# A change to a kernel

A Trainium2 kernel in raw Bass. Each change is traced through the code before it is run; then its result is given, and at the end why.

## The inputs

From the reference program:

~~~python
kernel_name = 'mk_adj_preln_d4_adj_r2_6878c0'
~~~

The reference program's inputs, by name, type and shape:

~~~text
x: float32 [128, 128, 128]
adj: float32 [128, 128, 128]
nodemask: float32 [128, 128]
L0_gnn_weight: float32 [256, 128]
L0_gnn_bias: float32 [128]
L1_gnn_weight: float32 [5, 128, 128]
L1_gnn_w_ih: float32 [384, 128]
L1_gnn_w_hh: float32 [384, 128]
L1_gnn_b_ih: float32 [384]
L1_gnn_b_hh: float32 [384]
L2_gnn_gamma: float32 [128]
L2_gnn_beta: float32 [128]
L2_gnn_W_self: float32 [128, 128]
L2_gnn_W_neigh: float32 [128, 128]
L3_gnn_eps: float32 [1]
L3_gnn_W1: float32 [128, 256]
L3_gnn_b1: float32 [256]
L3_gnn_W2: float32 [256, 128]
L3_gnn_b2: float32 [128]
~~~

## The kernel

This version passes the check below. Parts that the changes do not touch are left out, as marked.

~~~python
from contextlib import ExitStack
import concourse.bass as bass
from concourse import mybir
from concourse.alu_op_type import AluOpType as ALU
F32 = mybir.dt.float32
F16 = mybir.dt.float16
I32 = mybir.dt.int32
ACT = mybir.ActivationFunctionType
AX = mybir.AxisListType.X
P = 128
GRAPHS = 128
GB = 4
RING = 4
NG = GRAPHS // GB
W = GB * P
# ... lines 16 to 26 left out
NQ = NG // SLOTS
def after(eng, sem, value):
    if not (isinstance(value, int) and value <= 0):
        eng.wait_ge(sem, value)
def staggered(eng, stages):
    head = max(lag for lag, _ in stages) + RING
    head += -head % RING
    def plain(t):
        for lag, stage in stages:
            if 0 <= t - lag < NG:
                stage((t - lag) // RING, (t - lag) % RING)
    for t in range(head):
        plain(t)
    with eng.Fori(0, (NG - head) // RING) as i:
        for u in range(RING):
            for lag, stage in stages:
                k = head + u - lag
                stage(i + k // RING, k % RING)
    for t in range(NG, NG + head - RING):
        plain(t)
def dma_count(q, b, back):
    return (b - back) % RING, 16 * (q + (b - back) // RING + 1)
def cols(tile, g, j=None):
    return tile[:, bass.ds(g * W, W)] if j is None else tile[:, bass.ds(g * W + j * P, P)]
def graphs(ap):
    return ap.rearrange("p (b d) -> p b d", b=GB)
def prepare(nc, c):
    with ExitStack() as ctx:
        sb = lambda name, shape, dt=F32: ctx.enter_context(nc.sbuf_tensor(name, shape, dt))
# ... lines 56 to 65 left out
        fold = [ctx.enter_context(nc.psum_tensor(f"fold{l}", [P, W], F32)) for l in range(LAYERS)]
# ... lines 67 to 71 left out
        def _(sp):
            for dst, src in ((msgT[:], c["msgT_in"].rearrange("l k c -> k l c")), (ihT[:], c["ihT_in"]),
                             (wide[:, LAYERS, :], c["hhT_in"]), (bih[:], c["bih_in"]), (bhh[:], c["bhh_in"]),
                             (c["mask"][:], c["mask_in"])):
                sp.dma_start(dst, src).then_inc(loaded, 16)
        @block.gpsimd
        def _(pool):
            nc.gpsimd.memset(c["ident"][:], 0.0).then_inc(ident0, 1)
            pool.wait_ge(ident0, 1)
            nc.gpsimd.affine_select(out=c["ident"][:], in_=c["ident"][:], compare_op=ALU.not_equal, fill=1.0,
                                    base=0, pattern=[[-1, P]], channel_multiplier=1).then_inc(ident_ok, 1)
            pool.wait_ge(extremes, 2)
            nc.gpsimd.partition_all_reduce(ext_all[:], ext[:], P,
                                           bass.bass_isa.ReduceOp.absmax).then_inc(spread, 1)
# ... lines 86 to 92 left out
        def _(dve):
            count = [0]
            def linked(ins):
                count[0] += 1
                ins.then_inc(link, 1)
                dve.wait_ge(link, count[0])
            nc.vector.memset(c["minus_half"][:], -0.5)
            nc.vector.memset(c["ones"][:], 1.0)
# ... lines 101 to 115 left out
            nc.vector.tensor_scalar(c["gscale"][:], top[:, 0:1], 1.0 / (SW * SH), None, ALU.mult)
            nc.vector.tensor_scalar(c["bhn"][:], bhh[:, 2:3], wscale[:], SH, ALU.mult, ALU.mult)
            nc.vector.tensor_tensor(c["brz"][:], bih[:, 0:2], bhh[:, 0:2], ALU.add)
            nc.vector.tensor_copy(c["bin"][:], bih[:, 2:3])
            hi, lo = (c[n][:].rearrange("p l e -> p (l e)") for n in ("w_hi", "w_lo"))
            linked(nc.vector.tensor_scalar(hi, flat, wscale[:], None, ALU.mult))
            nc.vector.scalar_tensor_tensor(lo, flat, wscale[:], hi, ALU.mult, ALU.subtract).then_inc(done, 1)
            dve.wait_ge(done, 1)
def statistics(nc, dve, x_of, stats, stats_done, mv, moments_done, var, var_ready, nth):
    def raw():
        for j in range(GB):
            last = nc.vector.bn_stats(stats[:, j, :], x_of(j))
        last.then_inc(stats_done, 1)
    def moments():
        dve.wait_ge(stats_done, nth)
        nc.vector.nop(nofuse=True)
        for j in range(GB):
            last = nc.vector.bn_aggr(mv[:, j, :], stats[:, j, :])
        last.then_inc(moments_done, 1)
    def variance():
        dve.wait_ge(moments_done, nth)
        nc.vector.tensor_scalar(var, mv[:, :, 1], LN_EPS, None, ALU.add).then_inc(var_ready, 1)
    return raw, moments, variance
def per_node(ap):
    return ap.to_broadcast([P, GB, P])
def layer0(nc, c):
    x, adjT, pattern, sums = c["x"], c["adjT"], c["pattern"], c["sums"]
    with ExitStack() as ctx:
        sb = lambda name, shape, dt=F32: ctx.enter_context(nc.sbuf_tensor(name, shape, dt))
        sem = lambda name: ctx.enter_context(nc.semaphore(name))
        ring = lambda name, n, shape, dt=F32: [sb(f"l0_{name}{b}", shape, dt) for b in range(n)]
        ps = lambda name, shape: ctx.enter_context(nc.psum_tensor(name, shape, F32))
# ... lines 148 to 157 stand in the diff
        var = ring("var", 2, [P, GB])
        rstd = ring("rstd", RING, [P, GB])
# ... lines 160 to 177 stand in the diff
            sp.dma_start(wcat[:], c["l0_w_in"].rearrange("(t k) o -> k t o", t=2)).then_inc(w_loaded, 16)
            sp.dma_start(bias[:], c["l0_b_in"].rearrange("p (b d) -> p b d", b=GB)).then_inc(w_loaded, 16)
            def load(q, b):
                g = RING * q + b
                after(sp, stats_done, g - 3)
# ... lines 183 to 189 stand in the diff
                  .then_inc(adj_loaded[b], 16)
            def keep(q, b):
                g = RING * q + b
# ... lines 193 to 199 stand in the diff
        def _(pool):
            def centre(q, b):
                g = RING * q + b
# ... lines 203 to 216 stand in the diff
                g = RING * q + b
                return statistics(nc, dve, lambda j: cols(x, g, j), stats[b % 2], stats_done, mv[b % 2],
                                  moments_done, var[b % 2][:], var_ready, g + 1)
            def raw(q, b):
                g = RING * q + b
                dve.wait_ge(x_loaded[b], dma_count(q, b, 0)[1])
                after(dve, centred, g - 1)
                of(q, b)[0]()
            def binary(q, b):
                g = RING * q + b
# ... lines 227 to 233 stand in the diff
                  .then_inc(row_done, 1)
            def inverse(q, b):
                dve.wait_ge(row_done, RING * q + b + 1)
# ... lines 237 to 247 stand in the diff
            def close(q, b):
                g = RING * q + b
# ... lines 250 to 257 stand in the diff
            def scale(q, b):
                g = RING * q + b
# ... lines 260 to 266 stand in the diff
                g = RING * q + b
                act.wait_ge(rows_turned, g + 1)
                after(act, first_done, g - 1)
                nc.scalar.activation(hT[b % 2][:], psH[:], ACT.Relu).then_inc(hT_done, 1)
                act.wait_ge(adj_turned, g + 1)
                after(act, second_done, g - 1)
                before, count = dma_count(q, b, 2)
                after(act, kept[before], count)
                nc.scalar.activation(aT[b % 2][:], psA[:], ACT.Copy).then_inc(aT_done, 1)
            def products(q, b):
# ... lines 277 to 290 stand in the diff
                g = RING * q + b
                pe.wait_ge(adj_loaded[b], dma_count(q, b, 0)[1])
                after(pe, aT_done, g)
                for j in range(GB):
                    last = nc.tensor.transpose(psA[:, j, :], adj[b][:, j, :], c["ident"][:])
                last.then_inc(adj_turned, 1)
# ... lines 297 to 304 stand in the diff
                after(pe, own_done, g - 1)
                for j in range(GB):
# ... lines 307 to 329 stand in the diff
    with ExitStack() as ctx:
        sb = lambda name, shape, dt=F32: ctx.enter_context(nc.sbuf_tensor(name, shape, dt))
        sem = lambda name: ctx.enter_context(nc.semaphore(name))
        ps = lambda name: ctx.enter_context(nc.psum_tensor(name, [P, W], F32))
        state = [sb(f"state{j}", [P, W]) for j in range(SLOTS)]
        state_hi = [sb(f"state_hi{j}", [P, W], F16) for j in range(SLOTS)]
        state_lo = [sb(f"state_lo{j}", [P, W], F16) for j in range(SLOTS)]
        node_hi = [sb(f"node_hi{b}", [P, W], F16) for b in range(2)]
        node_lo = [sb(f"node_lo{b}", [P, W], F16) for b in range(2)]
        agg_hi = [sb(f"agg_hi{b}", [P, W], F16) for b in range(2)]
        agg_lo = [sb(f"agg_lo{b}", [P, W], F16) for b in range(2)]
        cand = [sb(f"cand{b}", [P, W]) for b in range(2)]
        zgate = [sb(f"zgate{b}", [P, W]) for b in range(2)]
        diff = sb("diff", [P, W])
        rows = sb("rows", [P, W])
        stats = sb("l1_stats", [P, GB, 6])
        mv = sb("l1_mv", [P, GB, 2])
        var = sb("l1_var", [P, GB])
        rstd = sb("l1_rstd", [P, GB])
        psT = [ps(f"psT{b}") for b in range(2)]
        psQ = [ps(f"psQ{b}") for b in range(2)]
        psR, psZ, psI, psH = ps("psR"), ps("psZ"), ps("psI"), ps("psHn")
        (r_ready, z_ready, i_ready, h_ready, r_done, z_done, reset_done, pre_done, n_done, diff_done,
         gated, state_new) = (sem(n) for n in (
             "r_ready z_ready i_ready h_ready r_done z_done reset_done pre_done n_done diff_done "
             "gated state_new").split())
        (turned, node_hi_done, node_ready, agg_ready, agg_hi_done, agg_split, state_hi_done,
         state_ready) = (sem(n) for n in (
             "turned node_hi_done node_ready agg_ready agg_hi_done agg_split state_hi_done state_ready").split())
        (stats_done, moments_done, var_ready, rstd_ready, centred, rows_ready, out_turned, out_done) = (
            sem("l1_" + n) for n in (
                "stats_done moments_done var_ready rstd_ready centred rows_ready out_turned out_done").split())
        no_sum_done, sums_safe, roots_done = sem("no_sum_done"), sem("sums_safe"), sem("roots_done")
        block = ctx.enter_context(nc.Block())
        def place(q, k):
# ... lines 365 to 367 left out
            busy = not isinstance(group, int) or 0 <= group < NG
            return busy, since % QUAD < SLOTS, group, since % QUAD // SLOTS
        def steps_before(q, k):
            if isinstance(q, int):
# ... lines 372 to 381 left out
        def enters(q, k, by):
            busy, new, group, _ = place(q, k + by)
            return busy and new, group
        @block.tensor
        def _(pe):
            def gate(bank, gate_at, layer, hi, lo, start, stop):
                w_at = bass.ts(gate_at, P)
# ... lines 389 to 391 left out
            def turn(bank, src):
                for j in range(GB):
                    last = nc.tensor.transpose(bank[:, bass.ts(j, P)], src[:, bass.ts(j, P)], c["ident"][:])
                return last
            def transposes(q, k):
                busy, new, group, _ = place(q, k)
                b = k % 2
                if new:
                    left = group - SLOTS
                    if not (isinstance(left, int) and left < 0):
# ... lines 402 to 404 left out
                        turn(psT[b], state[k % SLOTS]).then_inc(out_turned, 1)
                    if busy:
                        pe.wait_ge(rows_ready, group + 1)
                        after(pe, node_ready, steps_before(q, k))
                        turn(psT[1 - b], rows).then_inc(turned, 1)
                elif busy:
# ... lines 411 to 414 left out
                    if past == 1 or isinstance(q, int):
                        pe.wait_ge(state_hi_done, steps_before(q, k - past + 1))
                    if past == 2 or isinstance(q, int):
                        after(pe, out_done, started - SLOTS + 1)
                    turn(psT[b], state[k % SLOTS]).then_inc(turned, 1)
            def aggregate(q, k):
                busy, _, group, _ = place(q, k)
                if not busy:
# ... lines 423 to 426 left out
                for j in range(GB):
                    at = bass.ts(j, P)
                    nc.tensor.matmul(psQ[b][:, at], node_hi[b][:, at], cols(pattern, group, j),
                                     start=True, stop=False)
                    last = nc.tensor.matmul(psQ[b][:, at], node_lo[b][:, at], cols(pattern, group, j),
                                            start=False, stop=True)
                last.then_inc(agg_ready, 1)
            def step(q, k):
                busy, _, _, layer = place(q, k)
                slot, b = k % SLOTS, k % 2
                before, this = steps_before(q, k), steps_before(q, k + 1)
                hi, lo = state_hi[slot][:], state_lo[slot][:]
                if busy:
                    pe.wait_ge(state_ready, this)
# ... lines 441 to 443 left out
                    gate(psH, N_, LAYERS, hi, lo, True, True).then_inc(h_ready, 1)
# ... lines 445 to 447 left out
                if busy:
                    pe.wait_ge(agg_split, this)
                    gate(psR, R_, layer, agg_hi[b][:], agg_lo[b][:], False, True).then_inc(r_ready, 1)
                    after(pe, pre_done, before)
                    gate(psI, N_, layer, agg_hi[b][:], agg_lo[b][:], True, True).then_inc(i_ready, 1)
                aggregate(q, k + 1)
                if busy:
# ... lines 455 to 459 left out
        def _(act):
            def node_high(q, k):
                busy, new, group, _ = place(q, k)
                if not busy:
# ... lines 464 to 467 left out
                else:
                    act.wait_ge(turned, steps_before(q, k + 1))
                after(act, agg_ready, steps_before(q, k - 1))
                nc.scalar.activation(node_hi[b][:], rows[:] if new else psT[b][:], ACT.Copy, scale=SH)\
                  .then_inc(node_hi_done, 1)
            def first_state(q, k):
                if enters(q, k, 0)[0]:
                    slot, b = k % SLOTS, k % 2
                    act.wait_ge(turned, steps_before(q, k + 1))
                    nc.scalar.activation(state[slot][:], psT[1 - b][:], ACT.Copy)
                    nc.scalar.activation(state_hi[slot][:], psT[1 - b][:], ACT.Copy, scale=SH)\
                      .then_inc(state_hi_done, 1)
            def aggregate_hi(q, k):
                if place(q, k)[0]:
                    b = k % 2
                    act.wait_ge(agg_ready, steps_before(q, k + 1))
                    after(act, z_ready, steps_before(q, k - 1))
                    nc.scalar.activation(agg_hi[b][:], psQ[b][:], ACT.Copy).then_inc(agg_hi_done, 1)
            def step(q, k):
                busy = place(q, k)[0]
                b = k % 2
                before, this = steps_before(q, k), steps_before(q, k + 1)
                node_high(q, k + 2)
                if busy:
                    act.wait_ge(r_ready, this)
                    after(act, state_new, steps_before(q, k - 1))
                    nc.scalar.activation(cand[b][:], psR[:], ACT.Sigmoid, bias=c["brz"][:, 0:1],
                                         scale=c["gscale"][:]).then_inc(r_done, 1)
                aggregate_hi(q, k + 1)
                if busy:
                    act.wait_ge(z_ready, this)
# ... lines 499 to 508 stand in the diff
                    act.wait_ge(state_new, before)
# ... lines 510 to 515 stand in the diff
            aggregate_hi(0, 0)
            quads(act, step)
        @block.gpsimd
        def _(pool):
            def root(group):
                pool.wait_ge(var_ready, group + 1)
                after(pool, rows_ready, group)
                nc.gpsimd.tensor_tensor(rstd[:], var[:], c["minus_half"][:], ALU.pow).then_inc(rstd_ready, 1)
            def centre(q, k, group):
                last_start = steps_before(q, k - STAGGER + 1)
                after(pool, turned, last_start)
                after(pool, node_ready, last_start)
                nc.gpsimd.tensor_tensor(graphs(rows[:]), graphs(cols(x, group)), per_node(mv[:, :, 0:1]),
                                        ALU.subtract).then_inc(centred, 1)
            def root_of_sums(q, part):
                at = sums[:, bass.ds(q * 2 * GB * SLOTS + part * GB, GB)]
                nc.gpsimd.tensor_tensor(at, at, c["minus_half"][:], ALU.pow).then_inc(roots_done, 1)
            def step(q, k):
                busy = place(q, k)[0]
                slot, b = k % SLOTS, k % 2
                before, this = steps_before(q, k), steps_before(q, k + 1)
                if busy:
                    pool.wait_ge(n_done, this)
                    after(pool, state_new, before)
                    nc.gpsimd.tensor_tensor(diff[:], state[slot][:], cand[b][:], ALU.subtract)\
                      .then_inc(diff_done, 1)
                    pool.wait_ge(diff_done, this)
                    pool.wait_ge(z_done, this)
                    nc.gpsimd.tensor_tensor(diff[:], diff[:], zgate[b][:], ALU.mult).then_inc(gated, 1)
                if enters(q, k, ROOT_AHEAD)[0]:
                    root(enters(q, k, ROOT_AHEAD)[1])
                if enters(q, k, CENTRE_AHEAD)[0]:
                    centre(q, k + CENTRE_AHEAD, enters(q, k, CENTRE_AHEAD)[1])
                if k % STAGGER in (1, 2) and k < QUAD:
                    root_of_sums(q, 2 * (k // STAGGER) + k % STAGGER - 1)
            for j in range(2):
                root(j)
                centre(0, STAGGER * j, j)
# ... lines 554 to 557 left out
        def _(dve):
            def of(group):
                return statistics(nc, dve, lambda j: cols(x, group, j), stats, stats_done, mv,
                                  moments_done, var[:], var_ready, group + 1)
            def raw(group):
                after(dve, moments_done, group)
                of(group)[0]()
            def moments(group):
                after(dve, centred, group)
                raw_, moments_, variance_ = of(group)
# ... lines 568 to 570 left out
            def make_rows(group):
                dve.wait_ge(centred, group + 1)
                dve.wait_ge(rstd_ready, group + 1)
                for j in range(GB):
                    last = nc.vector.tensor_scalar(rows[:, bass.ts(j, P)], rows[:, bass.ts(j, P)],
                                                   rstd[:, j:j + 1], 0.0, ALU.mult, ALU.max)
                last.then_inc(rows_ready, 1)
            def node_low(q, k):
                busy, new, _, _ = place(q, k)
                if busy:
# ... lines 581 to 585 left out
                slot = k % SLOTS
                dve.wait_ge(state_hi_done, steps_before(q, k + 1))
                nc.vector.scalar_tensor_tensor(state_lo[slot][:], state[slot][:], SH, state_hi[slot][:],
                                               ALU.mult, ALU.subtract).then_inc(state_ready, 1)
            def aggregate_low(q, k):
                if place(q, k)[0]:
                    b = k % 2
                    dve.wait_ge(agg_hi_done, steps_before(q, k + 1))
                    nc.vector.tensor_tensor(agg_lo[b][:], psQ[b][:], agg_hi[b][:], ALU.subtract)\
                       .then_inc(agg_split, 1)
            def leave(group, b):
                dve.wait_ge(out_turned, group + 1)
                for j in range(GB):
                    last = nc.vector.scalar_tensor_tensor(
                        cols(x, group, j), psT[b][:, bass.ts(j, P)],
                        c["mask"][:, bass.ds(group * GB + j, 1)], cols(x, group, j), ALU.mult, ALU.add)
                last.then_inc(out_done, 1)
            def update(q, k):
                if place(q, k)[0]:
                    dve.wait_ge(gated, steps_before(q, k + 1))
                    nc.vector.tensor_tensor(state[k % SLOTS][:], cand[k % 2][:], diff[:], ALU.add)\
                      .then_inc(state_new, 1)
            def step(q, k):
                busy = place(q, k)[0]
                b = k % 2
                this = steps_before(q, k + 1)
                node_low(q, k + 2)
                if busy:
                    dve.wait_ge(r_done, this)
                    dve.wait_ge(h_ready, this)
# ... lines 616 to 626 stand in the diff
                busy3, new3, _, _ = place(q, k + 3)
                if busy3 and not new3:
                    state_low(q, k + 3)
                if new2 and not (isinstance(group2, int) and group2 < SLOTS):
                    leave(group2 - SLOTS, b)
                for by, prepare_group in ((RAW_AHEAD, raw), (MOMENTS_AHEAD, moments), (ROWS_AHEAD, make_rows)):
                    if enters(q, k, by)[0]:
                        prepare_group(enters(q, k, by)[1])
            nc.vector.tensor_scalar(no_sum[:], sums[:], 0.0, None, ALU.is_equal).then_inc(no_sum_done, 1)
            raw(0)
            moments(0)
            dve.wait_ge(no_sum_done, 1)
            nc.vector.tensor_tensor(sums[:], sums[:], no_sum[:], ALU.add).then_inc(sums_safe, 1)
            make_rows(0)
            raw(1)
            moments(1)
            node_low(0, 0)
            state_low(0, 0)
            aggregate_low(0, 0)
            quads(dve, step)
            dve.wait_ge(out_done, NG)
def layer2(nc, c):
    x, adjT, sums = c["x"], c["adjT"], c["sums"]
    with ExitStack() as ctx:
        sb = lambda name, shape, dt=F32: ctx.enter_context(nc.sbuf_tensor(name, shape, dt))
        sem = lambda name: ctx.enter_context(nc.semaphore(name))
        ring = lambda name, n, shape, dt=F32: [sb(f"l2_{name}{b}", shape, dt) for b in range(n)]
        ps = lambda name, shape: ctx.enter_context(nc.psum_tensor(name, shape, F32))
        wcat = sb("l2_wcat", [P, 2, P])
        gb = sb("l2_gb", [P, 2])
        has_sum = sb("l2_has_sum", [P, NG * 2 * GB])
        rows = ring("rows", RING, [P, GB, P])
        xn = ring("xn", 2, [P, GB, P])
        aS = ring("aS", 2, [P, GB, P])
        xnT = ring("xnT", 2, [P, GB, P])
        u = ring("u", 2, [P, GB, P])
        own = ring("own", RING, [P, GB, P])
        pre = ring("pre", RING, [P, GB, P])
        soft = ring("soft", RING, [P, GB, P])
        stats = ring("stats", 2, [P, GB, 6])
        mv = ring("mv", 2, [P, GB, 2])
        var = ring("var", 2, [P, GB])
        rstd = ring("rstd", RING, [P, GB])
        stats2 = ring("stats2", 2, [P, GB, 6])
        mv2 = ring("mv2", RING, [P, GB, 2])
        var2 = ring("var2", 2, [P, GB])
        rstd2 = ring("rstd2", RING, [P, GB])
        psX = [ps(f"l2_psX{b}", [P, GB, P]) for b in range(2)]
        ps1 = [ps(f"l2_ps1{b}", [P, GB, 2 * P]) for b in range(2)]
        ps2 = [ps(f"l2_ps2{b}", [P, GB, P]) for b in range(2)]
        (w_loaded, w_link, w_ready, stats_done, moments_done, var_ready, rstd_ready, centred, rows_ready,
         stats2_done, moments2_done, var2_ready, rstd2_ready, xn_ready, aS_ready, xn_turned, xnT_done,
         first_done, u_done, own_done, second_done, pre_done, abs_done, exp_done, log_done, soft_done,
         x_done) = (
            sem("l2_" + n) for n in (
                "w_loaded w_link w_ready stats_done moments_done var_ready rstd_ready centred rows_ready "
                "stats2_done moments2_done var2_ready rstd2_ready xn_ready aS_ready xn_turned xnT_done "
                "first_done u_done own_done second_done pre_done abs_done exp_done log_done soft_done "
                "x_done").split())
        block = ctx.enter_context(nc.Block())
        @block.sync
        def _(sp):
            sp.dma_start(wcat[:, 0, :], c["l2_ws_in"]).then_inc(w_loaded, 16)
            sp.dma_start(wcat[:, 1, :], c["l2_wn_in"]).then_inc(w_loaded, 16)
            sp.dma_start(gb[:], c["l2_gb_in"]).then_inc(w_loaded, 16)
        @block.gpsimd
        def _(pool):
            def centre(q, b):
# ... lines 695 to 699 left out
                nc.gpsimd.tensor_tensor(rows[b][:], graphs(cols(x, g)), per_node(mv[b % 2][:, :, 0:1]),
# ... lines 701 to 706 left out
            def scale_adj(q, b):
                g = RING * q + b
                after(pool, second_done, g - 1)
                inner = sums[:, bass.ds(g * 2 * GB, GB)].rearrange("p (j o) -> p j o", o=1)
                nc.gpsimd.tensor_tensor(aS[b % 2][:], graphs(cols(adjT, g)), per_node(inner), ALU.mult)\
                  .then_inc(aS_ready, 1)
            def add(q, b):
                g = RING * q + b
                pool.wait_ge(soft_done, g + 1)
                nc.gpsimd.tensor_tensor(graphs(cols(x, g)), graphs(cols(x, g)), soft[b][:], ALU.add)\
                  .then_inc(x_done, 1)
            pool.wait_ge(w_ready, 1)
            staggered(pool, [(8, add), (3, scale_adj), (0, centre), (1, root2)])
            pool.wait_ge(x_done, NG)
        @block.vector
        def _(dve):
            def of_x(q, b):
                g = RING * q + b
                return statistics(nc, dve, lambda j: cols(x, g, j), stats[b % 2], stats_done, mv[b % 2],
# ... lines 726 to 729 left out
            def raw(q, b):
# ... lines 731 to 745 left out
            def outer(q, b):
                g = RING * q + b
                dve.wait_ge(second_done, g + 1)
                dve.wait_ge(own_done, g + 1)
                for j in range(GB):
                    last = nc.vector.scalar_tensor_tensor(pre[b][:, j, :], ps2[b % 2][:, j, :],
                                                          sums[:, bass.ds(g * 2 * GB + GB + j, 1)],
                                                          own[b][:, j, :], ALU.mult, ALU.add)
                last.then_inc(pre_done, 1)
            def finish(q, b):
# ... lines 756 to 758 left out
                nc.vector.scalar_tensor_tensor(flat(soft[b]), flat(pre[b]), 0.0, flat(soft[b]),
# ... lines 760 to 764 left out
            nc.vector.tensor_tensor(sums[:], sums[:], has_sum[:], ALU.mult).then_inc(w_link, 1)
            dve.wait_ge(w_link, 2)
            outer_part = sums[:].rearrange("p (g t j) -> p g t j", t=2, j=GB)[:, :, 1, :]
            nc.vector.tensor_scalar(outer_part, outer_part, -1.0, None, ALU.mult).then_inc(w_ready, 1)
            dve.wait_ge(w_ready, 1)
            staggered(dve, [(7, finish), (0, raw), (2, norm), (0, lambda q, b: of_x(q, b)[1]()), (5, outer),
# ... lines 771 to 773 left out
        def _(act):
            def scale(q, b):
# ... lines 776 to 778 left out
                for j in range(GB):
                    last = nc.scalar.activation(rows[b][:, j, :], rows[b][:, j, :], ACT.Relu,
                                                scale=rstd[b][:, j:j + 1])
                last.then_inc(rows_ready, 1)
            def turned(q, b):
                g = RING * q + b
                act.wait_ge(xn_turned, g + 1)
                after(act, first_done, g - 1)
                nc.scalar.activation(xnT[b % 2][:], psX[b % 2][:], ACT.Identity, bias=gb[:, 1:2],
                                     scale=gb[:, 0:1]).then_inc(xnT_done, 1)
            def products(q, b):
                g = RING * q + b
                act.wait_ge(first_done, g + 1)
                after(act, second_done, g - 1)
                nc.scalar.activation(u[b % 2][:], ps1[b % 2][:, :, P:2 * P], ACT.Copy).then_inc(u_done, 1)
                after(act, pre_done, g - 3)
                nc.scalar.activation(own[b][:], ps1[b % 2][:, :, 0:P], ACT.Copy).then_inc(own_done, 1)
            def magnitude(q, b):
                g = RING * q + b
                act.wait_ge(pre_done, g + 1)
                after(act, x_done, g - 3)
                nc.scalar.activation(soft[b][:], pre[b][:], ACT.Abs).then_inc(abs_done, 1)
            def exponential(q, b):
                act.wait_ge(abs_done, RING * q + b + 1)
                nc.scalar.activation(soft[b][:], soft[b][:], ACT.Exp, scale=-1.0).then_inc(exp_done, 1)
            def logarithm(q, b):
                act.wait_ge(exp_done, RING * q + b + 1)
                nc.scalar.activation(soft[b][:], soft[b][:], ACT.Ln, bias=1.0).then_inc(log_done, 1)
            nc.scalar.preload_act_table_set("natural_log_exp_and_others")
            act.wait_ge(w_loaded, 48)
            staggered(act, [(6, magnitude), (1, scale), (6, exponential), (3, products), (6, logarithm),
                            (2, turned)])
        @block.tensor
        def _(pe):
            def turn(q, b):
# ... lines 814 to 816 left out
                for j in range(GB):
                    last = nc.tensor.transpose(psX[b % 2][:, j, :], xn[b % 2][:, j, :], c["ident"][:])
                last.then_inc(xn_turned, 1)
            def first(q, b):
                g = RING * q + b
                pe.wait_ge(xnT_done, g + 1)
                after(pe, own_done, g - 1)
                for j in range(GB):
                    last = nc.tensor.matmul(ps1[b % 2][:, j, :], xnT[b % 2][:, j, :],
                                            wcat[:].rearrange("k t o -> k (t o)"), start=True, stop=True)
                last.then_inc(first_done, 1)
            def second(q, b):
                g = RING * q + b
                pe.wait_ge(u_done, g + 1)
                pe.wait_ge(aS_ready, g + 1)
                after(pe, pre_done, g - 1)
                for j in range(GB):
                    last = nc.tensor.matmul(ps2[b % 2][:, j, :], aS[b % 2][:, j, :], u[b % 2][:, j, :],
                                            start=True, stop=True)
                last.then_inc(second_done, 1)
            pe.wait_ge(w_ready, 1)
            staggered(pe, [(4, second), (3, first), (2, turn)])
def layer3(nc, c):
    x, adjT = c["x"], c["adjT"]
    HID = 2
    with ExitStack() as ctx:
        sb = lambda name, shape, dt=F32: ctx.enter_context(nc.sbuf_tensor(name, shape, dt))
        sem = lambda name: ctx.enter_context(nc.semaphore(name))
        ring = lambda name, n, shape, dt=F32: [sb(f"l3_{name}{b}", shape, dt) for b in range(n)]
        ps = lambda name, shape: ctx.enter_context(nc.psum_tensor(name, shape, F32))
# ... lines 847 to 852 left out
        rows = ring("rows", RING, [P, GB, P])
        aI = ring("aI", RING, [P, GB, P])
        gT = ring("gT", 2, [P, W])
        hid = ring("hid", 2, [P, HID, W])
        out = ring("out", RING, [P, GB, P])
        stats = ring("stats", 2, [P, GB, 6])
        mv = ring("mv", RING, [P, GB, 2])
        var = ring("var", 2, [P, GB])
        rstd = ring("rstd", RING, [P, GB])
        psG = [ps(f"l3_psG{b}", [P, W]) for b in range(2)]
        psA = [ps(f"l3_psA{b}", [P, HID, W]) for b in range(2)]
        psO = [ps(f"l3_psO{b}", [P, GB, P]) for b in range(2)]
        stored = [sem(f"l3_stored{b}") for b in range(RING)]
        (w_loaded, eps_ready, loop_ready, stats_done, moments_done, var_ready, rstd_ready, normed, rows_ready,
         aI_ready, mixed, gT_done, hidden, hid_done, projected, summed, out_ready) = (
            sem("l3_" + n) for n in (
                "w_loaded eps_ready loop_ready stats_done moments_done var_ready rstd_ready normed rows_ready "
                "aI_ready mixed gT_done hidden hid_done projected summed out_ready").split())
        block = ctx.enter_context(nc.Block())
        @block.sync
        def _(sp):
            for dst, src in ((w1[:], c["l3_w1_in"].rearrange("k (t o) -> k t o", t=HID)),
# ... lines 875 to 877 left out
                sp.dma_start(dst, src).then_inc(w_loaded, 16)
            def store(q, b):
                g = RING * q + b
                sp.wait_ge(out_ready, g + 1)
                sp.dma_start(c["out"][bass.ts(g, GB)].rearrange("b n d -> n b d"), out[b][:])\
                  .then_inc(stored[b], 16)
            staggered(sp, [(0, store)])
            for b in range(RING):
                sp.wait_ge(stored[b], 16 * NG // RING)
        @block.gpsimd
        def _(pool):
# ... lines 889 to 893 left out
            def loops(q, b):
                g = RING * q + b
                after(pool, mixed, g - 3)
                nc.gpsimd.tensor_tensor(aI[b][:], graphs(cols(adjT, g)), self_loop[:], ALU.add)\
                  .then_inc(aI_ready, 1)
            def bias(q, b):
# ... lines 900 to 903 left out
            staggered(pool, [(7, bias), (0, root), (1, loops)])
        @block.vector
        def _(dve):
            def of_x(q, b):
                g = RING * q + b
                return statistics(nc, dve, lambda j: cols(x, g, j), stats[b % 2], stats_done, mv[b],
                                  moments_done, var[b % 2][:], var_ready, g + 1)
            def raw(q, b):
                after(dve, rstd_ready, RING * q + b - 1)
                of_x(q, b)[0]()
            def norm(q, b):
# ... lines 915 to 917 left out
                for j in range(GB):
                    last = nc.vector.tensor_scalar(rows[b][:, j, :], cols(x, g, j), mv[b][:, j, 0:1],
# ... lines 920 to 924 left out
            def finish(q, b):
                g = RING * q + b
                dve.wait_ge(projected, g + 1)
                before, count = dma_count(q, b, RING)
                after(dve, stored[before], count)
                nc.vector.tensor_tensor(out[b][:], psO[b % 2][:], graphs(cols(x, g)), ALU.add)\
# ... lines 931 to 934 left out
            for j in range(GB):
                nc.vector.tensor_scalar(self_loop[:, j, :], c["ident"][:], eps1[:], None, ALU.mult)\
                  .then_inc(loop_ready, 1)
            staggered(dve, [(0, raw), (1, norm), (0, lambda q, b: of_x(q, b)[1]()), (1, clip), (6, finish),
                            (0, lambda q, b: of_x(q, b)[2]())])
        @block.scalar
        def _(act):
            def mixed_rows(q, b):
# ... lines 943 to 945 left out
                nc.scalar.activation(gT[b % 2][:], psG[b % 2][:], ACT.Copy).then_inc(gT_done, 1)
            def hidden_rows(q, b):
# ... lines 948 to 950 left out
                for t in range(HID):
                    last = nc.scalar.activation(hid[b % 2][:, t, :], psA[b % 2][:, t, :], ACT.Relu,
                                                bias=b1[:, t:t + 1])
                last.then_inc(hid_done, 1)
            act.wait_ge(w_loaded, 5 * 16)
            staggered(act, [(3, hidden_rows), (2, mixed_rows)])
        @block.tensor
        def _(pe):
            def mix(q, b):
# ... lines 960 to 963 left out
                for j in range(GB):
                    last = nc.tensor.matmul(psG[b % 2][:, bass.ts(j, P)], rows[b][:, j, :], aI[b][:, j, :],
# ... lines 966 to 974 left out
            def project(q, b):
# ... lines 976 to 978 left out
                for j in range(GB):
                    for t in range(HID):
                        last = nc.tensor.matmul(psO[b % 2][:, j, :], hid[b % 2][:, t, bass.ts(j, P)], w2[:, t, :],
# ... lines 982 to 984 left out
            staggered(pe, [(5, project), (3, hide), (2, mix)])
def gnn_stack_kernel(nc, c):
    with ExitStack() as ctx:
        sb = lambda name, shape, dt=F32: ctx.enter_context(nc.sbuf_tensor(name, shape, dt))
        c["x"] = sb("x", [P, NG * W])
        c["adjT"] = sb("adjT", [P, NG * W])
        c["sums"] = sb("sums", [P, NG * 2 * GB])
        c["no_sum"] = sb("no_sum", [P, NG * 2 * GB], mybir.dt.uint8)
        c["w_hi"] = sb("w_hi", [P, LAYERS + 1, GATES * P], F16)
        c["w_lo"] = sb("w_lo", [P, LAYERS + 1, GATES * P], F16)
        c["ident"] = sb("ident", [P, P])
        c["ones"] = sb("ones", [P, 1])
        c["minus_half"] = sb("minus_half", [P, GB])
        c["mask"] = sb("mask", [P, GRAPHS])
        c["gscale"] = sb("gscale", [P, 1])
        c["bhn"] = sb("bhn", [P, 1])
        c["brz"] = sb("brz", [P, 2])
        c["bin"] = sb("bin", [P, 1])
        with nc.sbuf_tensor("pattern", [P, NG * W], F16) as c["pattern"]:
# ... lines 1004 to 1008 left out
def kernel(**inputs):
# ... lines 1010 to 1014 left out
    spread = lambda v: np.ascontiguousarray(np.broadcast_to(np.tile(v, GB), (P, W)))
    arrays = {
        "x_in": a["x"], "adj_in": a["adj"],
# ... lines 1018 to 1035 left out
~~~

## The check

Each version is built for the chip and then run in the instruction-level simulator with its race detector on. The run must end, and the outputs must be finite and agree with the reference within bounds. A version can fail by a data race, a semaphore race, a deadlock, NaN or inf, wrong values, a read of memory that it has not written, or a refusal by the build. The simulator fills memory that was never written with NaN and refuses most reads of bytes that still belong to an earlier tile.

## Change 1, to the kernel above

~~~diff
--- before.py
+++ after.py
@@ -148,10 +148,10 @@
         wcat = sb("l0_wcat", [P, 2, P])
         bias = sb("l0_bias", [P, GB, P])
         adj = ring("adj", RING, [P, GB, P])
-        hn = ring("hn", 2, [P, GB, P])
+        hn = ring("hn", RING, [P, GB, P])
         hT = ring("hT", 2, [P, GB, P])
         aT = ring("aT", 2, [P, GB, P])
-        u = ring("u", 2, [P, GB, P])
+        u = ring("u", 2, [P, GB, P + 1])
         pre = ring("pre", 2, [P, GB, P])
         stats = ring("stats", 2, [P, GB, 6])
         mv = ring("mv", 2, [P, GB, 2])
@@ -160,18 +160,21 @@
         rinv = ring("rinv", 2, [P, GB])
         psA, psH = ps("l0_psA", [P, GB, P]), ps("l0_psH", [P, GB, P])
         ps1 = [ps(f"l0_ps1{b}", [P, GB, 2 * P]) for b in range(2)]
-        ps2, psS = ps("l0_ps2", [P, GB, P]), ps("l0_psS", [P, W])
+        ps2 = ps("l0_ps2", [P, 2, W])
+        of_graph = lambda j: ps2[:, j // 2, bass.ds(j % 2 * (P + 1), P + 1)]
+        row_part = ps2[:, :, 0:2 * (P + 1)].rearrange("p t (j d) -> p t j d", j=2)[:, :, :, P]
+        column_part = ps2[:, 1, W - GB:W]
         w_loaded = sem("l0_w_loaded")
         x_loaded = [sem(f"x_loaded{b}") for b in range(RING)]
         adj_loaded = [sem(f"adj_loaded{b}") for b in range(RING)]
         kept = [sem(f"kept{b}") for b in range(RING)]
         (stats_done, moments_done, var_ready, rstd_ready, centred, rows_ready, pattern_done, rows_turned,
-         adj_turned, hT_done, aT_done, first_done, sums_ready, u_done, own_done, sums_done, biased, row_done,
-         rinv_done, second_done, gathered, x_done) = (
+         adj_turned, hT_done, aT_done, first_done, columns_ready, u_done, own_done, columns_done, sums_done,
+         ones_set, biased, row_done, rinv_done, second_done, gathered, x_done) = (
             sem("l0_" + n) for n in (
                 "stats_done moments_done var_ready rstd_ready centred rows_ready pattern_done rows_turned "
-                "adj_turned hT_done aT_done first_done sums_ready u_done own_done sums_done biased row_done "
-                "rinv_done second_done gathered x_done").split())
+                "adj_turned hT_done aT_done first_done columns_ready u_done own_done columns_done "
+                "sums_done ones_set biased row_done rinv_done second_done gathered x_done").split())
         block = ctx.enter_context(nc.Block())
         @block.sync
         def _(sp):
@@ -183,7 +186,7 @@
                 nc.sync.nop(nofuse=True)
                 sp.dma_start(graphs(cols(x, g)), c["x_in"][bass.ts(g, GB)].rearrange("b n d -> n b d"))\
                   .then_inc(x_loaded[b], 16)
-                after(sp, sums_ready, g - 3)
+                after(sp, columns_ready, g - 3)
                 after(sp, pattern_done, g - 3)
                 nc.sync.nop(nofuse=True)
                 sp.dma_start(adj[b][:], c["adj_in"][bass.ts(g, GB)].rearrange("b n d -> n b d"))\
@@ -193,7 +196,7 @@
                 sp.wait_ge(aT_done, g + 1)
                 nc.sync.nop(nofuse=True)
                 sp.dma_start(graphs(cols(adjT, g)), aT[b % 2][:]).then_inc(kept[b], 16)
-            staggered(sp, [(3, keep), (0, load)])
+            staggered(sp, [(4, keep), (0, load)])
             for b in range(RING):
                 sp.wait_ge(kept[b], 16 * NG // RING)
         @block.gpsimd
@@ -203,14 +206,14 @@
                 pool.wait_ge(var_ready, g + 1)
                 nc.gpsimd.tensor_tensor(rstd[b][:], var[b % 2][:], c["minus_half"][:], ALU.pow)\
                   .then_inc(rstd_ready, 1)
-                after(pool, rows_turned, g - 1)
-                nc.gpsimd.tensor_tensor(hn[b % 2][:], graphs(cols(x, g)), per_node(mv[b % 2][:, :, 0:1]),
+                after(pool, rows_turned, g - 3)
+                nc.gpsimd.tensor_tensor(hn[b][:], graphs(cols(x, g)), per_node(mv[b % 2][:, :, 0:1]),
                                         ALU.subtract).then_inc(centred, 1)
             def add_bias(q, b):
                 g = RING * q + b
                 pool.wait_ge(own_done, g + 1)
                 nc.gpsimd.tensor_tensor(pre[b % 2][:], pre[b % 2][:], bias[:], ALU.add).then_inc(biased, 1)
-            staggered(pool, [(4, add_bias), (1, centre)])
+            staggered(pool, [(5, add_bias), (1, centre)])
         @block.vector
         def _(dve):
             def of(q, b):
@@ -227,7 +230,17 @@
                 dve.wait_ge(adj_loaded[b], dma_count(q, b, 0)[1])
                 nc.vector.tensor_scalar(graphs(cols(pattern, g)), adj[b][:], 0.0, None, ALU.not_equal)\
                   .then_inc(pattern_done, 1)
+            def column_sums(q, b):
+                g = RING * q + b
+                dve.wait_ge(columns_ready, g + 1)
+                nc.vector.tensor_copy(sums[:, bass.ds(g * 2 * GB + GB, GB)], column_part)\
+                  .then_inc(columns_done, 1)
             def row_sums(q, b):
+                g = RING * q + b
+                dve.wait_ge(second_done, g + 1)
+                nc.vector.tensor_copy(sums[:, bass.ds(g * 2 * GB, GB)].rearrange("p (t j) -> p t j", t=2),
+                                      row_part).then_inc(sums_done, 1)
+            def safe_sums(q, b):
                 g = RING * q + b
                 dve.wait_ge(sums_done, g + 1)
                 nc.vector.tensor_scalar(rinv[b % 2][:], sums[:, bass.ds(g * 2 * GB, GB)], ROW_EPS, None, ALU.add)\
@@ -237,11 +250,10 @@
                 nc.vector.reciprocal(rinv[b % 2][:], rinv[b % 2][:]).then_inc(rinv_done, 1)
             def gather(q, b):
                 g = RING * q + b
-                dve.wait_ge(second_done, g + 1)
                 dve.wait_ge(biased, g + 1)
                 dve.wait_ge(rinv_done, g + 1)
                 for j in range(GB):
-                    last = nc.vector.scalar_tensor_tensor(pre[b % 2][:, j, :], ps2[:, j, :],
+                    last = nc.vector.scalar_tensor_tensor(pre[b % 2][:, j, :], of_graph(j)[:, 0:P],
                                                           rinv[b % 2][:, j:j + 1], pre[b % 2][:, j, :],
                                                           ALU.mult, ALU.add)
                 last.then_inc(gathered, 1)
@@ -250,8 +262,11 @@
                 dve.wait_ge(gathered, g + 1)
                 nc.vector.scalar_tensor_tensor(cols(x, g), pre[b % 2][:].rearrange("p b d -> p (b d)"), 0.0,
                                                cols(x, g), ALU.max, ALU.add).then_inc(x_done, 1)
-            staggered(dve, [(4, row_sums), (1, raw), (4, inverse), (1, lambda q, b: of(q, b)[1]()), (1, binary),
-                            (1, lambda q, b: of(q, b)[2]()), (4, gather), (4, close)])
+            for b in range(2):
+                nc.vector.memset(u[b][:, :, P:P + 1], 1.0).then_inc(ones_set, 1)
+            staggered(dve, [(5, row_sums), (1, raw), (5, safe_sums), (1, lambda q, b: of(q, b)[1]()),
+                            (5, inverse), (1, binary), (1, lambda q, b: of(q, b)[2]()), (5, gather),
+                            (3, column_sums), (5, close)])
             dve.wait_ge(x_done, NG)
         @block.scalar
         def _(act):
@@ -260,7 +275,7 @@
                 act.wait_ge(centred, g + 1)
                 act.wait_ge(rstd_ready, g + 1)
                 for j in range(GB):
-                    last = nc.scalar.activation(hn[b % 2][:, j, :], hn[b % 2][:, j, :], ACT.Copy,
+                    last = nc.scalar.activation(hn[b][:, j, :], hn[b][:, j, :], ACT.Copy,
                                                 scale=rstd[b][:, j:j + 1])
                 last.then_inc(rows_ready, 1)
             def turned(q, b):
@@ -277,14 +292,11 @@
                 g = RING * q + b
                 act.wait_ge(first_done, g + 1)
                 after(act, second_done, g - 1)
-                nc.scalar.activation(u[b % 2][:], ps1[b % 2][:, :, P:2 * P], ACT.Copy).then_inc(u_done, 1)
+                nc.scalar.activation(u[b % 2][:, :, 0:P], ps1[b % 2][:, :, P:2 * P], ACT.Copy).then_inc(u_done, 1)
                 after(act, x_done, g - 1)
                 nc.scalar.activation(pre[b % 2][:], ps1[b % 2][:, :, 0:P], ACT.Copy).then_inc(own_done, 1)
-                act.wait_ge(sums_ready, g + 1)
-                nc.scalar.activation(sums[:, bass.ds(g * 2 * GB, 2 * GB)], psS[:, 0:2 * GB], ACT.Copy)\
-                  .then_inc(sums_done, 1)
-            staggered(act, [(2, scale), (3, products), (2, turned)])
-            act.wait_ge(sums_done, NG)
+            staggered(act, [(2, scale), (3, turned), (4, products)])
+            act.wait_ge(own_done, NG)
         @block.tensor
         def _(pe):
             def turn(q, b):
@@ -297,8 +309,13 @@
                 pe.wait_ge(rows_ready, g + 1)
                 after(pe, hT_done, g)
                 for j in range(GB):
-                    last = nc.tensor.transpose(psH[:, j, :], hn[b % 2][:, j, :], c["ident"][:])
+                    last = nc.tensor.transpose(psH[:, j, :], hn[b][:, j, :], c["ident"][:])
                 last.then_inc(rows_turned, 1)
+                after(pe, columns_done, g)
+                for j in range(GB):
+                    last = nc.tensor.matmul(column_part[:, j:j + 1], adj[b][:, j, :], c["ones"][:],
+                                            start=True, stop=True)
+                last.then_inc(columns_ready, 1)
             def first(q, b):
                 g = RING * q + b
                 pe.wait_ge(hT_done, g + 1)
@@ -307,23 +324,18 @@
                     last = nc.tensor.matmul(ps1[b % 2][:, j, :], hT[b % 2][:, j, :],
                                             wcat[:].rearrange("k t o -> k (t o)"), start=True, stop=True)
                 last.then_inc(first_done, 1)
+            def second(q, b):
+                g = RING * q + b
+                pe.wait_ge(u_done, g + 1)
                 pe.wait_ge(aT_done, g + 1)
-                after(pe, sums_done, g)
-                for t, side in enumerate((aT[b % 2], adj[b])):
-                    for j in range(GB):
-                        last = nc.tensor.matmul(psS[:, t * GB + j:t * GB + j + 1], side[:, j, :], c["ones"][:],
-                                                start=True, stop=True)
-                last.then_inc(sums_ready, 1)
-            def second(q, b):
-                g = RING * q + b
-                pe.wait_ge(u_done, g + 1)
                 after(pe, gathered, g)
                 for j in range(GB):
-                    last = nc.tensor.matmul(ps2[:, j, :], aT[b % 2][:, j, :], u[b % 2][:, j, :],
+                    last = nc.tensor.matmul(of_graph(j), aT[b % 2][:, j, :], u[b % 2][:, j, :],
                                             start=True, stop=True)
                 last.then_inc(second_done, 1)
             pe.wait_ge(w_loaded, 32)
-            staggered(pe, [(4, second), (3, first), (2, turn)])
+            pe.wait_ge(ones_set, 2)
+            staggered(pe, [(5, second), (3, turn), (4, first)])
 def layer1(nc, c):
     x, pattern, w_hi, w_lo, sums, no_sum = (c[n] for n in "x pattern w_hi w_lo sums no_sum".split())
     R_, Z_, N_ = range(GATES)
@@ -499,10 +511,6 @@
                     after(act, gated, steps_before(q, k - 1))
                     nc.scalar.activation(zgate[b][:], psZ[:], ACT.Sigmoid, bias=c["brz"][:, 1:2],
                                          scale=c["gscale"][:]).then_inc(z_done, 1)
-                if busy:
-                    act.wait_ge(pre_done, this)
-                    nc.scalar.activation(cand[b][:], cand[b][:], ACT.Tanh, bias=c["bin"][:],
-                                         scale=c["gscale"][:]).then_inc(n_done, 1)
                 first_state(q, k + 2)
                 busy3, new3, _, _ = place(q, k + 3)
                 if busy3 and not new3:
@@ -510,6 +518,10 @@
                     slot = (k - 1) % SLOTS
                     nc.scalar.activation(state_hi[slot][:], state[slot][:], ACT.Copy, scale=SH)\
                       .then_inc(state_hi_done, 1)
+                if busy:
+                    act.wait_ge(pre_done, this)
+                    nc.scalar.activation(cand[b][:], cand[b][:], ACT.Tanh, bias=c["bin"][:],
+                                         scale=c["gscale"][:]).then_inc(n_done, 1)
             nc.scalar.preload_act_table_set("sigmoid_and_others")
             node_high(0, 0)
             first_state(0, 0)
@@ -616,11 +628,11 @@
                     nc.vector.scalar_tensor_tensor(cand[b][:], psH[:], c["bhn"][:], cand[b][:], ALU.add, ALU.mult)\
                       .then_inc(reset_done, 1)
                 aggregate_low(q, k + 1)
+                update(q, k - 1)
                 if busy:
                     dve.wait_ge(reset_done, this)
                     dve.wait_ge(i_ready, this)
                     nc.vector.tensor_tensor(cand[b][:], cand[b][:], psI[:], ALU.add).then_inc(pre_done, 1)
-                update(q, k - 1)
                 _, new2, group2, _ = place(q, k + 2)
                 if enters(q, k, 2)[0]:
                     state_low(q, k + 2)
~~~

### Trace

1. The hunks, in order.
- `hn` grows to 4 slots; `u` becomes [P, 4, 129].
- `ps2` becomes [P, 2, 512] and `psS` goes. New views are `of_graph`, `row_part` and `column_part`. New semaphores are `columns_ready`, `columns_done` and `ones_set`.
- SP `load` waits on `columns_ready`; `keep` moves to lag 4.
- Pool `centre` writes `hn[b]` after `rows_turned` g-3; `add_bias` moves to lag 5.
- DVE gains `column_sums` and a new `row_sums`; the old body becomes `safe_sums`; `gather` loses its `second_done` wait; the ones column of `u` is set by memset; new stage list; lags 5 and 3.
- ACT `scale` uses `hn[b]`; `products` writes `u[..., 0:P]` and loses the sums copy; new order and lags.
- PE `turn` gains column matmuls; `second` waits on `aT_done` and writes `of_graph(j)`; new order and lags.
- Layer 1: the Tanh moves after the `state_hi` copy; `update(q, k - 1)` moves ahead of the `pre_done` add.

2. PSUM space and layout. psA takes 1 bank, psH 1, ps1 2×2, ps2 2, so the total is 8, as before. A bank holds 512 fp32 columns.
- `of_graph(0)` is ps2 bank 0, columns 0..128; j=1 is bank 0, columns 129..257; j=2 and j=3 take the same columns of bank 1. Each output of 129 columns lies within one bank.
- `row_part` is columns 128 and 257 of both banks, in (t j) order, so graph 2t+j matches `sums` order.
- `column_part` is bank 1, columns 508..511. Its bytes are disjoint from `of_graph`, but it shares bank 1 with graphs 2 and 3, on all 128 partitions.

The Trainium skill, PSUM — Partial Sum Buffer, states that two engines on one bank and quadrant at once collide even on disjoint columns. Every PE write to bank 1 therefore has to be ordered against every DVE read of bank 1.

3. Order per step t. NG = 32 and head = 5+4 = 9, rounded up to 12; (32−12)/4 = 5 loop trips.
- PE: second(t−5), turn(t−3), first(t−4).
- DVE: row_sums(t−5), raw(t−1), safe_sums(t−5), moments(t−1), inverse(t−5), binary, variance, gather(t−5), column_sums(t−3), close(t−5).
- ACT: scale(t−2), turned(t−3), products(t−4).

4. The column matmuls of turn(g), at step g+3, write bank 1. Their waits are `rows_ready` ≥ g+1, `hT_done` ≥ g, `aT_done` ≥ g, `adj_loaded`, and `after(pe, columns_done, g)`. The last means column_sums(g−1) has finished; it sits at DVE step g+2, after gather(g−3). The DVE readers of bank 1 in step g+3, ahead of column_sums(g), are row_sums(g−2) and gather(g−2).

Are the column matmuls of g ordered against those two reads? Take g = 2, t = 5.
- PE runs second(0), which raises `second_done` to 1, and then turn(2).
- DVE row_sums(0) waits only on `second_done` ≥ 1 and reads `row_part`, which includes bank 1 columns 128 and 257. gather(0) reads `of_graph(2)` and `of_graph(3)`.
- The column matmuls of graph group 2 wait on `columns_done` ≥ 2. That is column_sums(1) at DVE step 4, which precedes row_sums(0).
- `rows_ready` ≥ 3 comes from ACT scale(2) at step 4. It depends on `centred` 3 and hence on variance(2) at DVE step 3. Before it on ACT stands products(−1), which does not exist.
- `hT_done` ≥ 2 and `aT_done` ≥ 2 come from turned(1), which waits on `first_done` ≥ 0 and `second_done` ≥ 0.

No wait in turn(2) reaches DVE step 5. In the other direction, DVE waits on `columns_ready` ≥ 3 only in column_sums(2), which comes after gather(0). So PE writes bank 1 columns 508..511 while DVE may be reading bank 1 in row_sums(0) or gather(0).

5. Middle trip, g = 15, t = 18. `columns_done` ≥ 15 is DVE step 17. scale(15) at ACT step 17 follows products(12) at step 16, which waits on `x_done` ≥ 11, that is close(10) at DVE step 15. Nothing covers gather(13) at step 18. At g = 31, t = 34, the column matmuls are unordered against row_sums(29) and gather(29) in the same way. The conflict recurs for every g from 2 to 31.

6. Is second(g), at step g+5, ordered against the DVE reads of bank 1? `after(pe, gathered, g)` covers gather(g−1) at step g+4. column_sums(g+1) comes after that gather in the same DVE step and reads bank 1. PE waits on `columns_done` ≥ g+2 only in turn(g+2), which follows second(g). For g = 1, second(1) at step 6 may write bank 1 while column_sums(2) reads it. This is a second bank conflict, met one step later.

7. Is there a deadlock in layer 0?
- second(g) needs `u_done` g+1 from products(g) at step g+4, which needs first(g) at PE step g+4.
- first(g) needs `hT_done` g+1 from turned(g) at step g+3.
- turned(g) waits on `second_done` ≥ g−1, that is second(g−2) at PE step g+3, which stands ahead of turn(g). It also waits on `kept` of g−2, issued at SP step g+2.
- load(g) needs `columns_ready` ≥ g−3, that is turn(g−4) at PE step g−1.
- column_sums(t−3) needs turn(t−3) of the same step, which needs only DVE step t−1.
- products(g) needs `x_done` ≥ g−1, that is close(g−2) at step g+3.

Every wait points backwards in t or earlier in the same step, so no cycle forms.

8. SBUF accesses.
- `hn[b]` is rewritten by centre(g) after `rows_turned` ≥ g−3, which covers the reader g−4.
- `adj[b]` reuse waits on `columns_ready`, which follows the transposes on PE.
- The ones column of `u` is written before `pe.wait_ge(ones_set, 2)`; ACT writes only columns 0..127.
- gather's lost `second_done` wait is carried by row_sums → `sums_done` → `row_done` → `rinv_done`.
- `rinv[b % 2]` is rewritten by safe_sums(g) after row_sums(g), which needs second(g), which needs `gathered` ≥ g.
- `mv[b % 2]` reuse is covered by `after(dve, centred, g - 1)`.
- SBUF growth is about 4 KiB per partition. The total cannot be formed, because lines are left out.

9. Values. Column 128 of `of_graph(j)` is aTᵀ·1, the same as the old t=0 sum. `column_part` is adjᵀ·1 and goes to offset GB, as before. All these matmuls use start=True and stop=True, so a cleared written-bit loses no accumulation.

10. Layer 1. The `state_hi` copy waits on `state_new` ≥ before, that is update(k−1). That update now stands ahead of `pre_done`(k) on DVE and needs `gated` of k−1, which needs `n_done` of k−1 from the previous ACT step. The Tanh then waits on `pre_done`, whose add itself waits on `reset_done` and `i_ready`. The printed waits show no cycle. The definitions of `place` and `steps_before` are partly left out.

11. Weighing. The printed lines show no build fault and no cycle, and the values match. The first fault met is in layer 0 at t = 5: the column matmuls of group 2 write ps2 bank 1 unordered against row_sums(0) and gather(0). The pair second(1) and column_sums(2) follows at the next step. The ordering is missing on every schedule. The forecast is a PSUM bank conflict reported as a data race.

Verdict before the run: it fails with a data race (chance of passing: 10 in 100).

### Result

The version failed with a data race.

~~~text
PsumBankConflict: PSUM bank conflict (core 0): PE WRITE(l0_ps2) and the earlier DVE READ(l0_ps2) both use PSUM bank 7, partitions 0-31, and nothing orders them: the earlier instruction is DVE instruction #64 and engine PE is only synchronized with DVE instructions through #53.
Prior Instruction I-579 : DVE TensorCopy wait:S[l0_columns_ready]>=2 out=[dt.float32@sums_set+12:[[256, 128], [1, 4]]] in=[dt.float32@l0_ps2_set+1020:[[1024, 128], [1, 4]]]  update:S[l0_columns_done]++1
Current Instruction I-1558 :  PE Matmult out=[dt.float32@l0_ps2_set+512:[[1024, 128], [1, 129]]] in=[dt.float32@l0_u0_set+258:[[516, 128], [1, 129]], dt.float32@l0_aT0_set+256:[[512, 128], [1, 128]]] start_tensor_calc=True stop_tensor_calc=True tile_size=(128, 128) tile_position=(0, 0) 
  Fi
~~~

## Trying a fix

Step 6 found it, here for g = 0: `columns_ready`>=2 and `sums_set+12` identify `column_sums(1)`, DVE #64. PE's `l0_ps2_set+512` with `l0_u0_set` is `second(0)`, graph 2, synchronized only through #53. Step 4's reverse pair also needs `gathered`; handing over bank 1 in `turn` orders both.

~~~diff
--- before.py
+++ after.py
@@ -312,9 +312,10 @@
                     last = nc.tensor.transpose(psH[:, j, :], hn[b][:, j, :], c["ident"][:])
                 last.then_inc(rows_turned, 1)
-                after(pe, columns_done, g)
+                after(pe, gathered, g - 1)
                 for j in range(GB):
                     last = nc.tensor.matmul(column_part[:, j:j + 1], adj[b][:, j, :], c["ones"][:],
                                             start=True, stop=True)
                 last.then_inc(columns_ready, 1)
+                pe.wait_ge(columns_done, g + 1)
             def first(q, b):
                 g = RING * q + b
~~~

`gathered` >= g-1 puts the column matmuls of g after row_sums(g-2) and gather(g-2); `columns_done` >= g+1 puts every later `second` after column_sums(g). The largest count is 32, which DVE reaches. The new risk is a cycle, but DVE step g+3 needs only `second(g-2)`, already issued, and earlier PE steps. The partly hidden layer 1 reordering is the main remaining doubt. Chance of passing: 86 in 100.

The patched version passed the check.

The run confirms both waits together; neither was tested alone, and the patched version was not run on a chip. The patch cures the fault. It gives up overlap: `first(g-1)` now also stands behind `column_sums(g)`. A wait in `second` for `columns_done` >= g+2, its count held to 32, should spare that if `turn` also keeps `after(pe, columns_done, g)`, which orders the column matmuls of group 1 after `column_sums(0)`; this variant was not run. "needs only `second(g-2)`" is false: `column_sums(g)` also needs the column matmuls of `turn(g)`, issued just before the new wait.

## Why change 1 failed

The rule comes from the Trainium skill, PSUM — Partial Sum Buffer: two engines on one bank and quadrant at the same time collide even on disjoint columns. Before the change the sums had a bank of their own, `psS`, guarded by `after(pe, sums_done, g)`. A chip would be harmed when the accesses overlap: the same page measured status 1004 and wrong reads. That was not run for this kernel.

The trace in hindsight. The verdict ranked the wrong pair first; the reported pair is of step 6's kind. Steps 2 and 6 decided it.

Step 3 is false in giving a head of 12 and 5 loop trips to every engine: that holds for PE, DVE and Pool, while ACT and SP, whose largest lag is 4, have a head of 8 and 6 trips. The order per step is unaffected.

Step 6 is false in "met one step later"; its pair of `second(1)` and `column_sums(2)` is real but not the first. The conflict starts at g = 0, with `second(0)` at step 5 against `column_sums(1)` of DVE step 4.

Step 11 is false in "The first fault met is in layer 0 at t = 5: the column matmuls of group 2". `second(0)` precedes `turn(2)` on PE in that step, so its conflict comes first. The pair that step 11 names is unordered in the failing code too, but it was not the one reported.

Steps 8 (SBUF total) and 10 rested on left-out lines. The build accepted the space, and the patched version, which keeps the reordering of layer 1, ran to the end and passed.

To carry over. When two matmul outputs are packed into one PSUM bank, check every PE write against every other engine's read or write of that bank in the same quadrant, whatever the columns. Start at g = 0, where a guarded wait such as `after(pe, gathered, g)` emits nothing.
